# A change to a kernel

A Trainium2 kernel in raw Bass. Each change is traced through the code before it is run; then its result is given, and at the end why.

## The inputs

From the reference program:

~~~python
kernel_name = 'mk_adj_ffn_d1_adj_r2_3ab2ab'
~~~

The reference program's inputs, by name, type and shape:

~~~text
x: float32 [1354, 256]
adj: float32 [1354, 1354]
L0_gnn_weight: float32 [256, 256]
L0_gnn_bias: float32 [256]
L0_ffn_router_w: float32 [256, 8]
L0_ffn_router_b: float32 [8]
L0_ffn_w1: float32 [8, 256, 512]
L0_ffn_b1: float32 [8, 512]
L0_ffn_wg: float32 [8, 512, 512]
L0_ffn_bg: float32 [8, 512]
L0_ffn_wv: float32 [8, 512, 512]
L0_ffn_bv: float32 [8, 512]
L0_ffn_w2: float32 [8, 512, 256]
L0_ffn_b2: float32 [8, 256]
~~~

## The kernel

This version passes the check below. Parts that the changes do not touch are left out, as marked.

~~~python
from contextlib import ExitStack
import concourse.bass as bass
from concourse import mybir
F32 = mybir.dt.float32
F16 = mybir.dt.float16
I32 = mybir.dt.int32
U32 = mybir.dt.uint32
ALU = mybir.AluOpType
ACT = mybir.ActivationFunctionType
AX = mybir.AxisListType.X
EPS = 1e-5
P = 128
S_ADJ = 1024.0
S_W = 64.0
S_X = 2.0
def gnn_moe(nc, x, adj, gnn_w, gnn_b, router_w, router_b, w1, b1, wg, bg, wv, bv, w2, b2, out, rows_dram):
    N, D = x.shape
    E, _, H = w1.shape
    NT = -(-N // P)
    KD, KH = D // P, H // P
    ROW = D + E
    MAXT = (2 * N + E * P) // P
    LIN = MAXT + NT + 3
    C_W1, C_WG, C_WV, C_W2 = 0, KD * H, KD * H + KH * H, KD * H + 2 * KH * H
    C_END = C_W2 + KH * D
    HALF = C_WV
    PIECE = 1024
    assert C_END == 2 * HALF and HALF % PIECE == 0
    PIECES = C_END // PIECE
    CONV0 = 1
    SH = S_X * S_W
    SV = SH * S_W
    H_SB = 4.0 * S_X * S_W
    D_SC = S_ADJ ** -0.5
    OUT_STORES = 16 * NT
    X_PARTS = [(0, 4), (4, N // P)]
    LN_PARTS = [(0, 4), (4, NT)]
    def rows(t):
        return min(P, N - t * P)
    ctx = ExitStack()
    with ctx:
        def sb(name, shape, dt=F32):
            return ctx.enter_context(nc.sbuf_tensor(name, shape, dt))
        def sem(name):
            return ctx.enter_context(nc.semaphore(name))
        bank = [ctx.enter_context(nc.psum_tensor(f"bank{i}", [P, 512], F32)) for i in range(8)]
        ident = sb("ident", [P, P])
        before = sb("before", [P, P], F16)
        ones = sb("ones", [P, P], F16)
        iota_p = sb("iota_p", [P, P], F16)
        iota_s = sb("iota_s", [P, E * NT], F16)
        iota_e = sb("iota_e", [P, 2, E])
        token1 = sb("token1", [P, NT])
# ... lines 54 to 58 left out
        x_sb = sb("x_sb", [P, NT, D])
# ... lines 60 to 73 left out
        mv = sb("mv", [P, NT, 2])
        var1 = sb("var1", [P, NT])
        rstd1 = sb("rstd1", [P, NT])
        xn1 = sb("xn1", [P, 2, D])
        xnT1 = sb("xnT1", [P, 2, KD, NT * P], F16)
        h_sb = sb("h_sb", [P, NT, D])
        h_hi = sb("h_hi", [P, NT, D], F16)
# ... lines 81 to 86 left out
        mv2 = sb("mv2", [P, 2, 2])
        rstd2 = sb("rstd2", [P, 2])
        row = sb("row", [P, 4, ROW])
# ... lines 90 to 110 left out
        tiles_below = sb("tiles_below", [1, E, E])
        first = sb("first", [1, E])
        skip = sb("skip", [1, E - 1])
        passed = xn1[0:1].rearrange("p s d -> p (s d)")[:, 0:LIN * (E - 1)].rearrange("p (t e) -> p t e", e=E - 1)
        column = sb("column", [1, LIN])
        follows = sb("follows", [1, E // 2])
        parts = sb("parts", [1, E // 2])
# ... lines 118 to 122 left out
        dst = sb("dst", [P, E * NT], U32)
        dst_of = sb("dst_of", [P, LIN], U32)
# ... lines 125 to 128 left out
        gates = sb("gates", [P, LIN, E])
        y_out = sb("y_out", [P, D])
        arena = adj_split[:, 0].rearrange("p t n -> p (t n)")
        used = [0]
        def view(n, dt=F16):
            w = n * (2 if dt == F32 else 1)
            v = arena[:, used[0]:used[0] + w]
            used[0] += w
            return v.bitcast(F32) if dt == F32 else v
        xT_hi = view(KD * P).rearrange("p (k n) -> p k n", k=KD)
        xT_lo = view(KD * P).rearrange("p (k n) -> p k n", k=KD)
        hT_hi = view(KH * P).rearrange("p (k n) -> p k n", k=KH)
        hT_lo = view(KH * P).rearrange("p (k n) -> p k n", k=KH)
        silu = view(KH * P, F32).rearrange("p (k n) -> p k n", k=KH)
        gated = view(KH * P, F32).rearrange("p (k n) -> p k n", k=KH)
        y_sb = view(D, F32)
        landing = view(ROW, F32)
        xg = view(ROW, F32)
        gT_hi = view(KH * P).rearrange("p (k n) -> p k n", k=KH)
        gT_lo = view(KH * P).rearrange("p (k n) -> p k n", k=KH)
        x_in = [sem(f"x_in{n}") for n in range(3)]
# ... lines 150 to 154 left out
        row_out = [sem(f"row_out{s}") for s in range(4)]
        out_written = sem("out_written")
        summed = sem("summed")
        consts = sem("consts")
# ... lines 159 to 181 left out
        var_ready = sem("var_ready")
        rstd2_ready = sem("rstd2_ready")
        xn2_ready = sem("xn2_ready")
        xT2_psum = sem("xT2_psum")
        xT2_ready = sem("xT2_ready")
        score_psum = sem("score_psum")
        negm_ready = sem("negm_ready")
# ... lines 189 to 195 left out
        table_ready = sem("table_ready")
        src_ready = sem("src_ready")
        dst_ready = sem("dst_ready")
        w_zero = sem("w_zero")
# ... lines 200 to 202 left out
        first_copied = sem("first_copied")
        src_copied = sem("src_copied")
        dst_kept = sem("dst_kept")
        dst_copied = sem("dst_copied")
        gathered = sem("gathered")
        xg_ready = sem("xg_ready")
        xT_psum = sem("xT_psum")
        xhi_ready = sem("xhi_ready")
        x_ready = sem("x_ready")
        hid_psum = sem("hid_psum")
        hid_hi = sem("hid_hi")
# ... lines 214 to 221 left out
        y_ready = sem("y_ready")
        zero_ready = sem("zero_ready")
        block = ctx.enter_context(nc.Block())
        def expert_columns(buf, slot):
            v = buf[:, slot]
            return (v[:, C_W1:C_WG].rearrange("p (k n) -> p k n", k=KD), v[:, C_WG:C_WV].rearrange("p (k n) -> p k n", k=KH),
                    v[:, C_WV:C_W2].rearrange("p (k n) -> p k n", k=KH), v[:, C_W2:C_END].rearrange("p (k n) -> p k n", k=KH))
        def tiles_in_all(eng):
            return eng.value_load(table[0:1, E // 2:E // 2 + 1], min_val=E, max_val=MAXT)
        def expert_pair(eng, pair):
            word = eng.value_load(table[0:1, bass.ds(pair, 1)], min_val=0, max_val=(1 << 15) - 1)
            def field(value, least, most):
                return nc.s_assert_within(value, least, most, skip_runtime_bounds_check_because="the word was packed from such values")
            t0 = field(word & 63, 0, MAXT)
            n0 = field((word >> 6) & 15, 1, NT)
            n1 = field((word >> 10) & 15, 1, NT)
            t1 = nc.s_assert_within(t0 + n0, 1, MAXT, skip_runtime_bounds_check_because="all tiles together are MAXT at most")
            return [(0, 2 * pair, (2 * pair + (E - 1)) % E, t0, n0, t0 + 2),
                    (1, 2 * pair + 1, 2 * pair, t1, n1, (t1 + 2) * (word >> 14))]
# ... lines 241 to 251 left out
            def load_weights(e, g):
                if g == 0:
                    parts = ((w1, C_W1, C_WG), (wg, C_WG, C_WV))
                else:
                    parts = ((wv, C_WV, C_W2), (w2, C_W2, C_END))
                for src, a, b in parts:
                    v = src[bass.ds(e, 1)].rearrange("e (k p) n -> p (e k) n", p=P)
                    sp.dma_start(stage[:, a:b].rearrange("p (k n) -> p k n", k=v.shape[1]), v).then_inc(stage_in[g], 16)
# ... lines 260 to 278 left out
        def _(pool):
# ... lines 280 to 287 left out
            pool.iota(spare[:], [[1, 1]], base=N + 1, channel_multiplier=1, allow_small_or_imprecise_dtypes=True).then_inc(consts, 1)
            pool.memset(below[:], 1.0).then_inc(consts, 1)
            pool.memset(follows[:], float(1 << 14)).then_inc(consts, 1)
            pool.iota(tile_no[:], [[1, LIN]], base=0, channel_multiplier=0, allow_small_or_imprecise_dtypes=True).then_inc(consts, 1)
            pool.wait_ge(consts, 12)
            pool.affine_select(out=ident[:], in_=ident[:], compare_op=ALU.not_equal, fill=1.0, base=0,
                               pattern=[[-1, P]], channel_multiplier=1).then_inc(consts, 1)
            pool.affine_select(out=before[:], in_=ones[:], compare_op=ALU.is_gt, fill=0.0, base=0,
                               pattern=[[1, P]], channel_multiplier=-1).then_inc(consts, 1)
            pool.affine_select(out=below[:], in_=below[:], compare_op=ALU.is_gt, fill=0.0, base=0,
                               pattern=[[1, E], [-1, E]], channel_multiplier=0).then_inc(consts, 1)
            pool.memset(follows[:, E // 2 - 1:E // 2], 0.0).then_inc(consts, 1)
            for n, (a, b) in enumerate(LN_PARTS):
                pool.wait_ge(mv_ready, n + 1)
                pool.tensor_tensor(rstd1[:, a:b], var1[:, a:b], minus_half[:, a:b], ALU.pow).then_inc(rstd1_ready, 1)
                pool.wait_ge(rstd1_ready, n + 1)
                for t in range(a, b):
                    r = rows(t)
                    if t >= 2:
                        pool.wait_ge(xT1_psum, t - 1)
                    pool.tensor_scalar(xn1[0:r, t % 2, :], x_sb[0:r, t, :], mv[0:r, t, 0:1], rstd1[0:r, t:t + 1],
                                       ALU.subtract, ALU.mult).then_inc(xn1_ready, 1)
            for w in (w_hi, w_lo):
                pool.memset(w[:, 1, C_W2:C_END].bitcast(F32), 0.0).then_inc(w_zero, 1)
            pool.memset(gates[:, 0, :], 0.0).then_inc(w_zero, 1)
            pool.iota(dst_of[:, 0:1], [[1, 1]], base=N, channel_multiplier=1).then_inc(w_zero, 1)
            pool.wait_ge(zero_ready, 1)
            pool.dma_start(out[N:N + P, :], y_out[:]).then_inc(summed, 16)
# ... lines 316 to 318 left out
            def add_bias(t):
                r = rows(t)
                pool.tensor_tensor(x_sb[0:r, t, :], x_sb[0:r, t, :], gnn_b_sb[0:r, :], ALU.add).then_inc(xb_ready, 1)
# ... lines 322 to 338 left out
                                                 w_hi[:, 0, b:b + PIECE // 2], ALU.subtract)
                    if (a + PIECE) % HALF == 0:
                        ins.then_inc(w_ready, 1)
            def gather(to):
                pool.indirect_dma_start(out=to, out_offset=None, in_=rows_dram,
                                        in_offset=bass.IndirectOffsetOnAxis(ap=src_i[:, 0:1], axis=0)).then_inc(gathered, 16)
            def gather_column(c, copied, tile, count):
                pool.tensor_copy(src_i[:], src[:, bass.ds(c, 1)]).then_inc(copied, 1)
                pool.tensor_copy(dst_of[:, bass.ds(tile + 1, 1)], dst[:, bass.ds(c, 1)]).then_inc(dst_kept, 1)
                pool.wait_ge(table_ready, 1)
                pool.wait_ge(copied, count)
                gather(landing)
            def add_rows(tile1):
                pool.wait_ge(y_ready, tile1 + 1)
                pool.wait_ge(summed, 16 * tile1 + 16)
                pool.tensor_copy(dst_i[:], dst_of[:, bass.ds(tile1, 1)]).then_inc(dst_copied, 1)
                pool.wait_ge(table_ready, 1)
                pool.wait_ge(dst_copied, tile1 + 1)
                pool.indirect_dma_start(out=out, out_offset=bass.IndirectOffsetOnAxis(ap=dst_i[:, 0:1], axis=0),
                                        in_=y_out[:], in_offset=None, compute_op=ALU.add).then_inc(summed, 16)
            for s in range(4):
                pool.wait_ge(row_out[s], 16 * len(range(s, NT, 4)))
            pool.wait_ge(src_ready, 1)
            gather(xg)
            pool.wait_ge(dst_ready, 1)
            pool.tensor_copy(dst_of[:, 1:2], dst[:, 0:1]).then_inc(dst_kept, 1)
            pool.wait_ge(table_ready, 2)
            total = tiles_in_all(pool)
            c1 = pool.value_load(columns[0:1, 1:2], min_val=0, max_val=E * NT - 1)
            pool.wait_ge(gathered, 16)
            pool.tensor_copy(gates[:, 1, :], xg[:, D:ROW])
            gather_column(c1, first_copied, 1, 1)
            pool.wait_ge(w_zero, 4)
            pool.wait_ge(out_written, OUT_STORES)
            with pool.Fori(0, total) as i:
                left, kept = i + 1, i + 2
                pool.wait_ge(dst_kept, left)
                pool.wait_ge(gathered, 16 * i + 32)
                c = pool.value_load(columns[0:1, bass.ds(kept, 1)], min_val=0, max_val=E * NT - 1)
                pool.wait_ge(table_ready, 1)
                pool.wait_ge(xT_psum, left)
                pool.tensor_copy(xg[:, 0:D], landing[:, 0:D])
                pool.tensor_copy(gates[:, bass.ds(kept, 1), :], landing[:, D:ROW].unsqueeze(1)).then_inc(xg_ready, 1)
                pool.wait_ge(xg_ready, left)
                gather_column(c, src_copied, kept, left)
                add_rows(i)
            pool.wait_ge(dst_kept, total + 1)
            add_rows(total)
            pool.wait_ge(summed, 16 * total + 32)
            pool.wait_ge(gathered, 16 * total + 32)
        @block.scalar
        def _(act):
# ... lines 391 to 394 left out
            for n, b in enumerate((b1, bg, bv)):
                act.dma_start(bias_rows[n * E * KH:(n + 1) * E * KH, :], b.rearrange("e (k p) -> (e k) p", p=P)).then_inc(small_in, 16)
            act.wait_ge(gnn_w_in, 16)
            act.wait_ge(consts, 16)
            act.activation(gnn_w_hi[:], gnn_w_sb[:], ACT.Copy, scale=S_W).then_inc(gnn_w_scaled, 1)
            def adj_hi(j):
                r = rows(j)
                act.wait_ge(adj_in[j % 4], 16 * (j // 4 + 1))
                act.activation(adj_split[0:r, 0, j, :], adj_stage[j % 4][0:r, :], ACT.Copy, scale=S_ADJ).then_inc(adj_hi_ready, 1)
            def h_copy(t):
                r = rows(t)
                act.wait_ge(h_psum, t + 1)
                act.activation(h_sb[0:r, t, :], bank[t % 2][0:r, 0:D], ACT.Copy, scale=H_SB / SH).then_inc(h_ready, 1)
            def xT1_copy(t):
                r = rows(t)
                act.wait_ge(xT1_psum, t + 1)
                act.activation(xnT1[:, 0, :, t * P:t * P + r],
                               bank[2 + t % 2][:, 0:KD * P].rearrange("p (k n) -> p k n", k=KD)[:, :, 0:r],
                               ACT.Copy, scale=S_X).then_inc(xT1_hi, 1)
# ... lines 414 to 428 left out
            def weights_hi(slot, g, piece):
                a = g * HALF + piece * PIECE
                return act.activation(w_hi[:, slot, a:a + PIECE], stage[:, a:a + PIECE], ACT.Copy, scale=S_W)
            def xT2_copy(t):
                r, s = rows(t), t % 2
                act.wait_ge(xT2_psum, t + 1)
                act.activation(xnT2[:, s, :, 0:r], bank[2][:, 0:KD * P].rearrange("p (k n) -> p k n", k=KD)[:, :, 0:r],
                               ACT.Copy).then_inc(xT2_ready, 1)
            def exps(t):
                r, s = rows(t), t % 2
                act.wait_ge(negm_ready, t + 1)
                act.activation(ex[0:r, s, :], sc[0:r, s, :], ACT.Exp, bias=neg_m[0:r, s:s + 1],
                               accum_out=esum[0:r, s:s + 1]).then_inc(exp_ready, 1)
            for t in range(NT + 1):
                if t >= 1:
                    xT2_copy(t - 1)
                if CONV0 <= t < CONV0 + PIECES:
                    g, piece = divmod(t - CONV0, PIECES // 2)
                    a = (t - CONV0) * PIECE
                    if piece == 0:
                        act.wait_ge(stage_in[g], 32)
                    weights_hi(0, g, piece)
                    act.activation(stage[:, a:a + PIECE], stage[:, a:a + PIECE], ACT.Copy, scale=S_W).then_inc(w_hi_ready, 1)
                if t >= 1:
                    exps(t - 1)
            def x_hi(i):
                act.wait_ge(xT_psum, i + 1)
                act.activation(xT_hi, bank[7][:, 0:KD * P].rearrange("p (k n) -> p k n", k=KD), ACT.Copy,
                               scale=S_X).then_inc(xhi_ready, 1)
            def weights_hi_group(e, slot, g):
                act.wait_ge(stage_in[g], 32 * e + 64)
                for piece in range(HALF // PIECE):
                    weights_hi(slot, g, piece).then_inc(w_hi_ready, 1)
            def scaled_y(i, e):
                act.wait_ge(table_ready, 1)
                act.wait_ge(y_sb_ready, i + 1)
                act.wait_ge(summed, 16 * i + 16)
                act.activation(y_out[:], y_sb, ACT.Copy, scale=gates[:, bass.ds(i, 1), bass.ds(e, 1)]).then_inc(y_ready, 1)
            def hidden(i, slot):
                for half in range(2):
                    act.wait_ge(hid_psum, 2 * i + (half + 1))
                    for m in (2 * half, 2 * half + 1):
                        ins = act.activation(hT_hi[:, m, :], bank[half][:, (m % 2) * P:(m % 2 + 1) * P], ACT.Identity,
                                             bias=bias_of[:, slot, 0, m:m + 1])
                    ins.then_inc(hid_hi, 1)
                x_hi(i + 1)
            def gated_units(i, slot):
                for f in range(KH + 1):
                    if f < KH:
                        act.wait_ge(gv_psum, KH * i + (f + 1))
                        act.activation(silu[:, f, :], bank[2 + f][:, 0:P], ACT.Silu, scale=1.0 / SV,
                                       bias=bias_of[:, slot, 1, f:f + 1]).then_inc(silu_ready, 1)
                    if f >= 1:
                        act.wait_ge(gated_f32, KH * i + f)
                        act.activation(gT_hi[:, f - 1, :], gated[:, f - 1, :], ACT.Copy,
                                       scale=1.0 / SV).then_inc(gated_hi, 1)
            act.activation(warm[:], eps[:, 0:1], ACT.Silu)
            act.wait_ge(table_ready, 1)
            x_hi(0)
            with act.Fori(0, E // 2) as pair:
                for slot, e, e_before, t0, n, split_by in expert_pair(act, pair):
                    hidden(t0, slot)
# ... lines 491 to 508 left out
        def _(dve):
            links = [0]
            def mark(ins):
                links[0] += 1
                ins.then_inc(chain, 1)
                return links[0]
            def after(marked):
                dve.wait_ge(chain, marked)
# ... lines 517 to 538 left out
            def xT1_lo(t):
                r = rows(t)
                dve.wait_ge(xT1_hi, t + 1)
                dve.scalar_tensor_tensor(out=xnT1[:, 1, :, t * P:t * P + r],
                                         in0=bank[2 + t % 2][:, 0:KD * P].rearrange("p (k n) -> p k n", k=KD)[:, :, 0:r],
                                         scalar=S_X, in1=xnT1[:, 0, :, t * P:t * P + r],
                                         op0=ALU.mult, op1=ALU.subtract).then_inc(xT1_ready, 1)
# ... lines 546 to 570 left out
            def weights_lo(slot, g, piece):
                a = g * HALF + piece * PIECE
                return dve.scalar_tensor_tensor(out=w_lo[:, slot, a:a + PIECE], in0=stage[:, a:a + PIECE], scalar=S_W,
                                                in1=w_hi[:, slot, a:a + PIECE], op0=ALU.mult, op1=ALU.subtract)
            def residual(t):
                r, s = rows(t), t % 2
                dve.wait_ge(agg_psum, t + 1)
                dve.wait_ge(xb_ready, t + 1)
                dve.scalar_tensor_tensor(out=x_sb[0:r, t, :], in0=bank[s][0:r, 0:D], scalar=dinv_out[0:r, t:t + 1],
                                         in1=x_sb[0:r, t, :], op0=ALU.mult, op1=ALU.add).then_inc(x1_ready, 1)
            def normalise(t):
                r, s = rows(t), t % 2
                dve.wait_ge(rstd2_ready, t + 1)
                if t >= 4:
                    dve.wait_ge(row_out[t % 4], 16 * (t // 4))
                dve.tensor_scalar(row[0:r, t % 4, 0:D], x_sb[0:r, t, :], mv2[0:r, s, 0:1], rstd2[0:r, s:s + 1],
                                  ALU.subtract, ALU.mult).then_inc(xn2_ready, 1)
            def token_tiles(n, c, p):
                rc, sc_, rp, sp_ = rows(max(c, 0)), c % 2, rows(max(p, 0)), p % 2
# ... lines 590 to 649 left out
                    ins.then_inc(at_ready, 1)
                if c >= 0:
                    after(c6)
                    dve.scalar_tensor_tensor(out=row[0:rc, c % 4, D:ROW], in0=ex[0:rc, sc_, :], scalar=erec[0:rc, sc_:sc_ + 1],
                                             in1=mask[0:rc, c, :], op0=ALU.mult, op1=ALU.mult).then_inc(gate_ready, 1)
            dve.wait_ge(small_in, SMALL)
            dve.wait_ge(consts, 16)
            for t in range(NT):
                token_tiles(t, t - 1, t - 2)
            token_tiles(None, NT - 1, NT - 2)
# ... lines 660 to 693 left out
            a1 = mark(dve.tensor_tensor(column[:], column[:], tile_no[:], ALU.add))
            after(a1)
            dve.tensor_scalar(columns[:], column[:], float(E * NT - 1), None, ALU.min).then_inc(table_ready, 1)
            def x_lo(i):
                dve.wait_ge(xhi_ready, i + 1)
                dve.scalar_tensor_tensor(out=xT_lo, in0=bank[7][:, 0:KD * P].rearrange("p (k n) -> p k n", k=KD), scalar=S_X,
                                         in1=xT_hi, op0=ALU.mult, op1=ALU.subtract).then_inc(x_ready, 1)
            def weights_lo_group(e, slot, g):
                n = HALF // PIECE
                if g == 0:
                    after_e = nc.s_assert_within(e + 1, 1, E - 1, skip_runtime_bounds_check_because="it runs where an expert follows")
                    dve.tensor_copy(bias_of[:, slot], biases[:, :, bass.ds(after_e, 1), :].rearrange("p b e k -> p b (e k)"))
                for piece in range(n):
                    dve.wait_ge(w_hi_ready, 2 * n * e + (2 * n + g * n + piece + 1))
                    ins = weights_lo(slot, g, piece)
                ins.then_inc(w_ready, 1)
            def finish_y(i, e):
                dve.wait_ge(y_psum, i + 1)
                dve.scalar_tensor_tensor(out=y_sb, in0=bank[6][:, 0:D], scalar=1.0 / S_W,
                                         in1=b2_sb[:, bass.ds(e, 1), :].rearrange("p e d -> p (e d)"),
                                         op0=ALU.mult, op1=ALU.add).then_inc(y_sb_ready, 1)
            def hidden(i, slot, e_before):
                for half in range(2):
                    dve.wait_ge(hid_hi, 2 * i + (half + 1))
                    for m in (2 * half, 2 * half + 1):
                        ins = dve.scalar_tensor_tensor(out=hT_lo[:, m, :], in0=bank[half][:, (m % 2) * P:(m % 2 + 1) * P],
                                                       scalar=bias_of[:, slot, 0, m:m + 1], in1=hT_hi[:, m, :],
                                                       op0=ALU.add, op1=ALU.subtract)
                    ins.then_inc(hid_ready, 1)
                x_lo(i + 1)
                finish_y(i, e_before)
            def gated_units(i, slot):
                for f in range(KH + 1):
                    if f < KH:
                        dve.wait_ge(silu_ready, KH * i + (f + 1))
                        dve.scalar_tensor_tensor(out=gated[:, f, :], in0=bank[2 + f][:, P:2 * P], scalar=bias_of[:, slot, 2, f:f + 1],
                                                 in1=silu[:, f, :], op0=ALU.add, op1=ALU.mult).then_inc(gated_f32, 1)
                    if f >= 1:
                        dve.wait_ge(gated_hi, KH * i + f)
                        dve.scalar_tensor_tensor(out=gT_lo[:, f - 1, :], in0=gated[:, f - 1, :], scalar=1.0 / SV,
                                                 in1=gT_hi[:, f - 1, :], op0=ALU.mult, op1=ALU.subtract).then_inc(gated_ready, 1)
            x_lo(0)
            dve.wait_ge(b2_in, 16)
            with dve.Fori(0, E // 2) as pair:
                for slot, e, e_before, t0, n, split_by in expert_pair(dve, pair):
# ... lines 739 to 755 left out
        def _(pe):
            def three(o, a_hi, a_lo, b_hi, b_lo, start, stop):
                pe.matmul(o, a_hi, b_hi, start=start, stop=False, skip_group_check=True)
                pe.matmul(o, a_hi, b_lo, start=False, stop=False, skip_group_check=True)
                return pe.matmul(o, a_lo, b_hi, start=False, stop=stop, skip_group_check=True)
            pe.wait_ge(consts, 16)
            def xT1(t):
                r = rows(t)
                pe.wait_ge(xn1_ready, t + 1)
                if t >= 2:
                    pe.wait_ge(xT1_ready, t - 1)
                for k in range(KD):
                    ins = pe.transpose(bank[2 + t % 2][:, k * P:k * P + r], xn1[0:r, t % 2, k * P:(k + 1) * P], ident[0:r, 0:r])
                ins.then_inc(xT1_psum, 1)
            def h_rows(t):
                r = rows(t)
                pe.wait_ge(xT1_ready, t + 1)
                if t == 0:
                    pe.wait_ge(dve_consts, 1)
                if t >= 2:
                    pe.wait_ge(h_ready, t - 1)
                for k in range(KD):
                    ins = three(bank[t % 2][0:r, 0:D], xnT1[:, 0, k, t * P:t * P + r], xnT1[:, 1, k, t * P:t * P + r],
                                gnn_w_hi[:, k, :], gnn_w_lo[:, k, :], k == 0, k == KD - 1)
                ins.then_inc(h_psum, 1)
            def degrees(j):
                rj = rows(j)
                pe.wait_ge(adj_ready, j + 1)
                for t in range(NT):
                    r = rows(t)
                    for part in range(2):
                        ins = pe.matmul(bank[6][0:r, t:t + 1], adj_split[0:rj, part, j, t * P:t * P + r], ones[0:rj, 0:1],
                                        start=(j == 0 and t == 0 and part == 0), stop=(j == NT - 1 and part == 1), skip_group_check=True)
                return ins
# ... lines 790 to 815 left out
            def xT2(t):
                r, s = rows(t), t % 2
                pe.wait_ge(xn2_ready, t + 1)
                if t >= 1:
                    pe.wait_ge(xT2_ready, t)
                for k in range(KD):
                    ins = pe.transpose(bank[2][:, k * P:k * P + r], row[0:r, t % 4, k * P:(k + 1) * P], ident[0:r, 0:r])
                ins.then_inc(xT2_psum, 1)
            def score(t):
                r, s = rows(t), t % 2
                pe.wait_ge(xT2_ready, t + 1)
                if t >= 1:
                    pe.wait_ge(negm_ready, t)
                for k in range(KD):
                    ins = pe.matmul(bank[3][0:r, 0:E], xnT2[:, s, k, 0:r], router_w_sb[:, k, :], start=(k == 0), stop=(k == KD - 1))
                ins.then_inc(score_psum, 1)
            def ranks(t):
                r = rows(t)
                pe.wait_ge(mask_ready, t + 1)
                if t >= 1:
                    pe.wait_ge(at_ready, t)
                pe.matmul(bank[4][0:r, 0:E], before[0:r, 0:r], mask[0:r, t, :], start=True, stop=False)
                pe.matmul(bank[4][0:r, 0:E], ones[:, 0:r], seen[:, t, :], start=False, stop=True).then_inc(rank_psum, 1)
            def listing(t):
                r, s = rows(t), t % 2
                pe.wait_ge(at_ready, t + 1)
                for k in range(2):
                    ins = pe.matmul(bank[5][:, 0:E * NT], at_p[0:r, s, k, :], at_c[0:r, s, k, :],
                                    start=(t == 0 and k == 0), stop=(t == NT - 1 and k == 1), skip_group_check=True)
                ins.then_inc(list_psum, 1)
            def routing(t):
                score(t - 1)
                if t >= 2:
                    ranks(t - 2)
                if t >= 3:
                    listing(t - 3)
# ... lines 852 to 856 left out
            listing(NT - 2)
            listing(NT - 1)
            pe.matmul(bank[4][:, 0:E], ones[:, :], seen[:, NT, :], start=True, stop=True).then_inc(count_psum, 1)
            def xT(i, rows_there):
                pe.wait_ge(*rows_there)
                for k in range(KD):
                    ins = pe.transpose(bank[7][:, k * P:(k + 1) * P], xg[:, k * P:(k + 1) * P], ident[:, :])
                ins.then_inc(xT_psum, 1)
            pe.wait_ge(bias_ready, 1)
            pe.wait_ge(w_zero, 4)
            xT(0, (gathered, 16))
            pe.wait_ge(table_ready, 1)
            def output_layer(i, slot):
                w2_h, w2_l = expert_columns(w_hi, slot)[3], expert_columns(w_lo, slot)[3]
                for f in range(KH):
                    pe.wait_ge(gated_ready, KH * i + (f + 1))
                    ins = three(bank[6][:, 0:D], gT_hi[:, f, :], gT_lo[:, f, :], w2_h[:, f, :], w2_l[:, f, :],
                                f == 0, f == KH - 1)
                ins.then_inc(y_psum, 1)
            def expert_tile(i, e, slot, slot_before):
                w1_h, wg_h, wv_h, _ = expert_columns(w_hi, slot)
                w1_l, wg_l, wv_l, _ = expert_columns(w_lo, slot)
                pe.wait_ge(w_ready, 2 * e + 2)
                pe.wait_ge(x_ready, i + 1)
                for half in range(2):
                    for m in (2 * half, 2 * half + 1):
                        for k in range(KD):
                            c = slice(m * P, (m + 1) * P)
                            ins = three(bank[half][:, (m % 2) * P:(m % 2 + 1) * P], w1_h[:, k, c], w1_l[:, k, c],
                                        xT_hi[:, k, :], xT_lo[:, k, :], m % 2 == 0 and k == 0, k == KD - 1)
                    ins.then_inc(hid_psum, 1)
                xT(i + 1, (xg_ready, i + 1))
                output_layer(i, slot_before)
                def gate_value(f, k):
                    c = slice(f * P, (f + 1) * P)
                    three(bank[2 + f][:, 0:P], wg_h[:, k, c], wg_l[:, k, c], hT_hi[:, k, :], hT_lo[:, k, :], k == 0, k == KH - 1)
                    return three(bank[2 + f][:, P:2 * P], wv_h[:, k, c], wv_l[:, k, c], hT_hi[:, k, :], hT_lo[:, k, :],
                                 False, k == KH - 1)
# ... lines 895 to 911 left out
SMALL = 16 * 6
_INS = ["x", "adj", "L0_gnn_weight", "L0_gnn_bias", "L0_ffn_router_w", "L0_ffn_router_b", "L0_ffn_w1", "L0_ffn_b1",
        "L0_ffn_wg", "L0_ffn_bg", "L0_ffn_wv", "L0_ffn_bv", "L0_ffn_w2", "L0_ffn_b2"]
def kernel(**inputs):
# ... lines 916 to 921 left out
    for name in _INS:
        a = _np.ascontiguousarray(inputs[name])
        arrays[f"in_{name}"] = a
        args.append(nc.dram_tensor(f"in_{name}", a.shape, _mybir.dt.from_np(a.dtype), kind="ExternalInput").ap())
    n, d = inputs["x"].shape
    e = inputs["L0_ffn_b1"].shape[0]
    args.append(nc.dram_tensor("out", (n + P, d), _mybir.dt.float32, kind="ExternalOutput").ap())
    args.append(nc.dram_tensor("rows", (n, d + e), _mybir.dt.float32, kind="Internal").ap())
# ... lines 930 to 933 left out
~~~

## The check

Each version is built for the chip and then run in the instruction-level simulator with its race detector on. The run must end, and the outputs must be finite and agree with the reference within bounds. A version can fail by a data race, a semaphore race, a deadlock, NaN or inf, wrong values, a read of memory that it has not written, or a refusal by the build. The simulator fills memory that was never written with NaN and refuses most reads of bytes that still belong to an earlier tile. The race detector takes semaphore waits and drains, with what follows from them, as order. Queue order serves between TensorE's matmuls and transposes, except in the row-tile case below; on another engine it does not order a compute instruction's write after an earlier compute instruction's read, whatever the distance. It also counts as data races, when nothing orders them, two engines on one PSUM bank and 32-partition quadrant, reads included; two matmuls from different row tiles of one tiling mode into one bank and quadrant; and two Pool instructions in which different Q7 cores both read or both write the same 16 partitions, the cores being counted from each operand's start partition. A wait on an engine's compute instruction covers its earlier compute instructions. Most reads of SBUF or PSUM bytes last written under another tensor's name are refused, padding included.

## Change 1, to the kernel above

~~~diff
--- before.py
+++ after.py
@@ -12,7 +12,7 @@
 P = 128
 S_ADJ = 1024.0
 S_W = 64.0
-S_X = 2.0
+S_X = 1.0
 def gnn_moe(nc, x, adj, gnn_w, gnn_b, router_w, router_b, w1, b1, wg, bg, wv, bv, w2, b2, out, rows_dram):
     N, D = x.shape
     E, _, H = w1.shape
@@ -47,6 +47,7 @@
         ident = sb("ident", [P, P])
         before = sb("before", [P, P], F16)
         ones = sb("ones", [P, P], F16)
+        ident_half = sb("ident_half", [P, P], F16)
         iota_p = sb("iota_p", [P, P], F16)
         iota_s = sb("iota_s", [P, E * NT], F16)
         iota_e = sb("iota_e", [P, 2, E])
@@ -74,7 +75,7 @@
         mv = sb("mv", [P, NT, 2])
         var1 = sb("var1", [P, NT])
         rstd1 = sb("rstd1", [P, NT])
-        xn1 = sb("xn1", [P, 2, D])
+        xn = sb("xn", [P, 2, D])
         xnT1 = sb("xnT1", [P, 2, KD, NT * P], F16)
         h_sb = sb("h_sb", [P, NT, D])
         h_hi = sb("h_hi", [P, NT, D], F16)
@@ -111,7 +112,7 @@
         tiles_below = sb("tiles_below", [1, E, E])
         first = sb("first", [1, E])
         skip = sb("skip", [1, E - 1])
-        passed = xn1[0:1].rearrange("p s d -> p (s d)")[:, 0:LIN * (E - 1)].rearrange("p (t e) -> p t e", e=E - 1)
+        passed = xn[0:1].rearrange("p s d -> p (s d)")[:, 0:LIN * (E - 1)].rearrange("p (t e) -> p t e", e=E - 1)
         column = sb("column", [1, LIN])
         follows = sb("follows", [1, E // 2])
         parts = sb("parts", [1, E // 2])
@@ -135,15 +136,15 @@
             v = arena[:, used[0]:used[0] + w]
             used[0] += w
             return v.bitcast(F32) if dt == F32 else v
-        xT_hi = view(KD * P).rearrange("p (k n) -> p k n", k=KD)
-        xT_lo = view(KD * P).rearrange("p (k n) -> p k n", k=KD)
+        x_halves = view(2 * KD * P).rearrange("p (k n) -> p k n", n=P)
+        xT_hi, xT_lo = x_halves[:, 0:KD], x_halves[:, KD:2 * KD]
         hT_hi = view(KH * P).rearrange("p (k n) -> p k n", k=KH)
         hT_lo = view(KH * P).rearrange("p (k n) -> p k n", k=KH)
         silu = view(KH * P, F32).rearrange("p (k n) -> p k n", k=KH)
         gated = view(KH * P, F32).rearrange("p (k n) -> p k n", k=KH)
         y_sb = view(D, F32)
         landing = view(ROW, F32)
-        xg = view(ROW, F32)
+        xT_bank = bank[7][:, 0:KD * P].bitcast(F16).rearrange("p (k n) -> p k n", n=P)
         gT_hi = view(KH * P).rearrange("p (k n) -> p k n", k=KH)
         gT_lo = view(KH * P).rearrange("p (k n) -> p k n", k=KH)
         x_in = [sem(f"x_in{n}") for n in range(3)]
@@ -182,6 +183,7 @@
         var_ready = sem("var_ready")
         rstd2_ready = sem("rstd2_ready")
         xn2_ready = sem("xn2_ready")
+        row_hi = sem("row_hi")
         xT2_psum = sem("xT2_psum")
         xT2_ready = sem("xT2_ready")
         score_psum = sem("score_psum")
@@ -205,9 +207,7 @@
         dst_kept = sem("dst_kept")
         dst_copied = sem("dst_copied")
         gathered = sem("gathered")
-        xg_ready = sem("xg_ready")
         xT_psum = sem("xT_psum")
-        xhi_ready = sem("xhi_ready")
         x_ready = sem("x_ready")
         hid_psum = sem("hid_psum")
         hid_hi = sem("hid_hi")
@@ -222,6 +222,8 @@
         y_ready = sem("y_ready")
         zero_ready = sem("zero_ready")
         block = ctx.enter_context(nc.Block())
+        def halves(rows_f32):
+            return rows_f32[:, 0:D].bitcast(F16)
         def expert_columns(buf, slot):
             v = buf[:, slot]
             return (v[:, C_W1:C_WG].rearrange("p (k n) -> p k n", k=KD), v[:, C_WG:C_WV].rearrange("p (k n) -> p k n", k=KH),
@@ -294,6 +296,8 @@
                                pattern=[[-1, P]], channel_multiplier=1).then_inc(consts, 1)
             pool.affine_select(out=before[:], in_=ones[:], compare_op=ALU.is_gt, fill=0.0, base=0,
                                pattern=[[1, P]], channel_multiplier=-1).then_inc(consts, 1)
+            pool.affine_select(out=ident_half[:], in_=ones[:], compare_op=ALU.is_equal, fill=0.0, base=0,
+                               pattern=[[-1, P]], channel_multiplier=1).then_inc(consts, 1)
             pool.affine_select(out=below[:], in_=below[:], compare_op=ALU.is_gt, fill=0.0, base=0,
                                pattern=[[1, E], [-1, E]], channel_multiplier=0).then_inc(consts, 1)
             pool.memset(follows[:, E // 2 - 1:E // 2], 0.0).then_inc(consts, 1)
@@ -305,7 +309,7 @@
                     r = rows(t)
                     if t >= 2:
                         pool.wait_ge(xT1_psum, t - 1)
-                    pool.tensor_scalar(xn1[0:r, t % 2, :], x_sb[0:r, t, :], mv[0:r, t, 0:1], rstd1[0:r, t:t + 1],
+                    pool.tensor_scalar(xn[0:r, t % 2, :], x_sb[0:r, t, :], mv[0:r, t, 0:1], rstd1[0:r, t:t + 1],
                                        ALU.subtract, ALU.mult).then_inc(xn1_ready, 1)
             for w in (w_hi, w_lo):
                 pool.memset(w[:, 1, C_W2:C_END].bitcast(F32), 0.0).then_inc(w_zero, 1)
@@ -339,15 +343,17 @@
                                                  w_hi[:, 0, b:b + PIECE // 2], ALU.subtract)
                     if (a + PIECE) % HALF == 0:
                         ins.then_inc(w_ready, 1)
-            def gather(to):
-                pool.indirect_dma_start(out=to, out_offset=None, in_=rows_dram,
+            def gather():
+                pool.indirect_dma_start(out=landing, out_offset=None, in_=rows_dram,
                                         in_offset=bass.IndirectOffsetOnAxis(ap=src_i[:, 0:1], axis=0)).then_inc(gathered, 16)
-            def gather_column(c, copied, tile, count):
+            def next_tile(c, kept, copied, count, left):
+                pool.tensor_copy(gates[:, bass.ds(kept, 1), :], landing[:, D:ROW].unsqueeze(1))
+                pool.tensor_copy(dst_of[:, bass.ds(kept + 1, 1)], dst[:, bass.ds(c, 1)]).then_inc(dst_kept, 1)
                 pool.tensor_copy(src_i[:], src[:, bass.ds(c, 1)]).then_inc(copied, 1)
-                pool.tensor_copy(dst_of[:, bass.ds(tile + 1, 1)], dst[:, bass.ds(c, 1)]).then_inc(dst_kept, 1)
                 pool.wait_ge(table_ready, 1)
                 pool.wait_ge(copied, count)
-                gather(landing)
+                pool.wait_ge(xT_psum, left)
+                gather()
             def add_rows(tile1):
                 pool.wait_ge(y_ready, tile1 + 1)
                 pool.wait_ge(summed, 16 * tile1 + 16)
@@ -359,28 +365,22 @@
             for s in range(4):
                 pool.wait_ge(row_out[s], 16 * len(range(s, NT, 4)))
             pool.wait_ge(src_ready, 1)
-            gather(xg)
+            gather()
             pool.wait_ge(dst_ready, 1)
             pool.tensor_copy(dst_of[:, 1:2], dst[:, 0:1]).then_inc(dst_kept, 1)
             pool.wait_ge(table_ready, 2)
             total = tiles_in_all(pool)
             c1 = pool.value_load(columns[0:1, 1:2], min_val=0, max_val=E * NT - 1)
+            pool.wait_ge(w_zero, 4)
             pool.wait_ge(gathered, 16)
-            pool.tensor_copy(gates[:, 1, :], xg[:, D:ROW])
-            gather_column(c1, first_copied, 1, 1)
-            pool.wait_ge(w_zero, 4)
+            next_tile(c1, 1, first_copied, 1, 1)
             pool.wait_ge(out_written, OUT_STORES)
             with pool.Fori(0, total) as i:
-                left, kept = i + 1, i + 2
-                pool.wait_ge(dst_kept, left)
+                done, kept = i + 1, i + 2
+                pool.wait_ge(dst_kept, done)
                 pool.wait_ge(gathered, 16 * i + 32)
                 c = pool.value_load(columns[0:1, bass.ds(kept, 1)], min_val=0, max_val=E * NT - 1)
-                pool.wait_ge(table_ready, 1)
-                pool.wait_ge(xT_psum, left)
-                pool.tensor_copy(xg[:, 0:D], landing[:, 0:D])
-                pool.tensor_copy(gates[:, bass.ds(kept, 1), :], landing[:, D:ROW].unsqueeze(1)).then_inc(xg_ready, 1)
-                pool.wait_ge(xg_ready, left)
-                gather_column(c, src_copied, kept, left)
+                next_tile(c, kept, src_copied, done, kept)
                 add_rows(i)
             pool.wait_ge(dst_kept, total + 1)
             add_rows(total)
@@ -395,7 +395,7 @@
             for n, b in enumerate((b1, bg, bv)):
                 act.dma_start(bias_rows[n * E * KH:(n + 1) * E * KH, :], b.rearrange("e (k p) -> (e k) p", p=P)).then_inc(small_in, 16)
             act.wait_ge(gnn_w_in, 16)
-            act.wait_ge(consts, 16)
+            act.wait_ge(consts, 17)
             act.activation(gnn_w_hi[:], gnn_w_sb[:], ACT.Copy, scale=S_W).then_inc(gnn_w_scaled, 1)
             def adj_hi(j):
                 r = rows(j)
@@ -439,8 +439,15 @@
                 act.wait_ge(negm_ready, t + 1)
                 act.activation(ex[0:r, s, :], sc[0:r, s, :], ACT.Exp, bias=neg_m[0:r, s:s + 1],
                                accum_out=esum[0:r, s:s + 1]).then_inc(exp_ready, 1)
+            def row_halves(t):
+                r = rows(t)
+                act.wait_ge(xn2_ready, t + 1)
+                if t >= 4:
+                    act.wait_ge(row_out[t % 4], 16 * (t // 4))
+                act.activation(halves(row[0:r, t % 4, :])[:, 0:D], xn[0:r, t % 2, :], ACT.Copy, scale=S_X).then_inc(row_hi, 1)
             for t in range(NT + 1):
                 if t >= 1:
+                    row_halves(t - 1)
                     xT2_copy(t - 1)
                 if CONV0 <= t < CONV0 + PIECES:
                     g, piece = divmod(t - CONV0, PIECES // 2)
@@ -451,10 +458,9 @@
                     act.activation(stage[:, a:a + PIECE], stage[:, a:a + PIECE], ACT.Copy, scale=S_W).then_inc(w_hi_ready, 1)
                 if t >= 1:
                     exps(t - 1)
-            def x_hi(i):
+            def x_copy(i):
                 act.wait_ge(xT_psum, i + 1)
-                act.activation(xT_hi, bank[7][:, 0:KD * P].rearrange("p (k n) -> p k n", k=KD), ACT.Copy,
-                               scale=S_X).then_inc(xhi_ready, 1)
+                act.activation(x_halves, xT_bank, ACT.Copy).then_inc(x_ready, 1)
             def weights_hi_group(e, slot, g):
                 act.wait_ge(stage_in[g], 32 * e + 64)
                 for piece in range(HALF // PIECE):
@@ -471,7 +477,7 @@
                         ins = act.activation(hT_hi[:, m, :], bank[half][:, (m % 2) * P:(m % 2 + 1) * P], ACT.Identity,
                                              bias=bias_of[:, slot, 0, m:m + 1])
                     ins.then_inc(hid_hi, 1)
-                x_hi(i + 1)
+                x_copy(i + 1)
             def gated_units(i, slot):
                 for f in range(KH + 1):
                     if f < KH:
@@ -484,7 +490,7 @@
                                        scale=1.0 / SV).then_inc(gated_hi, 1)
             act.activation(warm[:], eps[:, 0:1], ACT.Silu)
             act.wait_ge(table_ready, 1)
-            x_hi(0)
+            x_copy(0)
             with act.Fori(0, E // 2) as pair:
                 for slot, e, e_before, t0, n, split_by in expert_pair(act, pair):
                     hidden(t0, slot)
@@ -581,9 +587,9 @@
             def normalise(t):
                 r, s = rows(t), t % 2
                 dve.wait_ge(rstd2_ready, t + 1)
-                if t >= 4:
-                    dve.wait_ge(row_out[t % 4], 16 * (t // 4))
-                dve.tensor_scalar(row[0:r, t % 4, 0:D], x_sb[0:r, t, :], mv2[0:r, s, 0:1], rstd2[0:r, s:s + 1],
+                if t >= 2:
+                    dve.wait_ge(xT2_psum, t - 1)
+                dve.tensor_scalar(xn[0:r, s, :], x_sb[0:r, t, :], mv2[0:r, s, 0:1], rstd2[0:r, s:s + 1],
                                   ALU.subtract, ALU.mult).then_inc(xn2_ready, 1)
             def token_tiles(n, c, p):
                 rc, sc_, rp, sp_ = rows(max(c, 0)), c % 2, rows(max(p, 0)), p % 2
@@ -650,10 +656,13 @@
                     ins.then_inc(at_ready, 1)
                 if c >= 0:
                     after(c6)
+                    dve.wait_ge(row_hi, c + 1)
+                    dve.scalar_tensor_tensor(out=halves(row[0:rc, c % 4, :])[:, D:2 * D], in0=xn[0:rc, sc_, :], scalar=S_X,
+                                             in1=halves(row[0:rc, c % 4, :])[:, 0:D], op0=ALU.mult, op1=ALU.subtract)
                     dve.scalar_tensor_tensor(out=row[0:rc, c % 4, D:ROW], in0=ex[0:rc, sc_, :], scalar=erec[0:rc, sc_:sc_ + 1],
                                              in1=mask[0:rc, c, :], op0=ALU.mult, op1=ALU.mult).then_inc(gate_ready, 1)
             dve.wait_ge(small_in, SMALL)
-            dve.wait_ge(consts, 16)
+            dve.wait_ge(consts, 17)
             for t in range(NT):
                 token_tiles(t, t - 1, t - 2)
             token_tiles(None, NT - 1, NT - 2)
@@ -694,10 +703,6 @@
             a1 = mark(dve.tensor_tensor(column[:], column[:], tile_no[:], ALU.add))
             after(a1)
             dve.tensor_scalar(columns[:], column[:], float(E * NT - 1), None, ALU.min).then_inc(table_ready, 1)
-            def x_lo(i):
-                dve.wait_ge(xhi_ready, i + 1)
-                dve.scalar_tensor_tensor(out=xT_lo, in0=bank[7][:, 0:KD * P].rearrange("p (k n) -> p k n", k=KD), scalar=S_X,
-                                         in1=xT_hi, op0=ALU.mult, op1=ALU.subtract).then_inc(x_ready, 1)
             def weights_lo_group(e, slot, g):
                 n = HALF // PIECE
                 if g == 0:
@@ -720,7 +725,6 @@
                                                        scalar=bias_of[:, slot, 0, m:m + 1], in1=hT_hi[:, m, :],
                                                        op0=ALU.add, op1=ALU.subtract)
                     ins.then_inc(hid_ready, 1)
-                x_lo(i + 1)
                 finish_y(i, e_before)
             def gated_units(i, slot):
                 for f in range(KH + 1):
@@ -732,7 +736,6 @@
                         dve.wait_ge(gated_hi, KH * i + f)
                         dve.scalar_tensor_tensor(out=gT_lo[:, f - 1, :], in0=gated[:, f - 1, :], scalar=1.0 / SV,
                                                  in1=gT_hi[:, f - 1, :], op0=ALU.mult, op1=ALU.subtract).then_inc(gated_ready, 1)
-            x_lo(0)
             dve.wait_ge(b2_in, 16)
             with dve.Fori(0, E // 2) as pair:
                 for slot, e, e_before, t0, n, split_by in expert_pair(dve, pair):
@@ -758,14 +761,14 @@
                 pe.matmul(o, a_hi, b_hi, start=start, stop=False, skip_group_check=True)
                 pe.matmul(o, a_hi, b_lo, start=False, stop=False, skip_group_check=True)
                 return pe.matmul(o, a_lo, b_hi, start=False, stop=stop, skip_group_check=True)
-            pe.wait_ge(consts, 16)
+            pe.wait_ge(consts, 17)
             def xT1(t):
                 r = rows(t)
                 pe.wait_ge(xn1_ready, t + 1)
                 if t >= 2:
                     pe.wait_ge(xT1_ready, t - 1)
                 for k in range(KD):
-                    ins = pe.transpose(bank[2 + t % 2][:, k * P:k * P + r], xn1[0:r, t % 2, k * P:(k + 1) * P], ident[0:r, 0:r])
+                    ins = pe.transpose(bank[2 + t % 2][:, k * P:k * P + r], xn[0:r, t % 2, k * P:(k + 1) * P], ident[0:r, 0:r])
                 ins.then_inc(xT1_psum, 1)
             def h_rows(t):
                 r = rows(t)
@@ -819,7 +822,7 @@
                 if t >= 1:
                     pe.wait_ge(xT2_ready, t)
                 for k in range(KD):
-                    ins = pe.transpose(bank[2][:, k * P:k * P + r], row[0:r, t % 4, k * P:(k + 1) * P], ident[0:r, 0:r])
+                    ins = pe.transpose(bank[2][:, k * P:k * P + r], xn[0:r, s, k * P:(k + 1) * P], ident[0:r, 0:r])
                 ins.then_inc(xT2_psum, 1)
             def score(t):
                 r, s = rows(t), t % 2
@@ -857,14 +860,16 @@
             listing(NT - 2)
             listing(NT - 1)
             pe.matmul(bank[4][:, 0:E], ones[:, :], seen[:, NT, :], start=True, stop=True).then_inc(count_psum, 1)
-            def xT(i, rows_there):
-                pe.wait_ge(*rows_there)
-                for k in range(KD):
-                    ins = pe.transpose(bank[7][:, k * P:(k + 1) * P], xg[:, k * P:(k + 1) * P], ident[:, :])
+            def xT(i):
+                pe.wait_ge(gathered, 16 * i + 16)
+                for part in range(2):
+                    for k in range(KD):
+                        a = part * D + k * P
+                        ins = pe.transpose(xT_bank[:, part * KD + k], halves(landing)[:, a:a + P], ident_half[:, :])
                 ins.then_inc(xT_psum, 1)
             pe.wait_ge(bias_ready, 1)
             pe.wait_ge(w_zero, 4)
-            xT(0, (gathered, 16))
+            xT(0)
             pe.wait_ge(table_ready, 1)
             def output_layer(i, slot):
                 w2_h, w2_l = expert_columns(w_hi, slot)[3], expert_columns(w_lo, slot)[3]
@@ -885,7 +890,7 @@
                             ins = three(bank[half][:, (m % 2) * P:(m % 2 + 1) * P], w1_h[:, k, c], w1_l[:, k, c],
                                         xT_hi[:, k, :], xT_lo[:, k, :], m % 2 == 0 and k == 0, k == KD - 1)
                     ins.then_inc(hid_psum, 1)
-                xT(i + 1, (xg_ready, i + 1))
+                xT(i + 1)
                 output_layer(i, slot_before)
                 def gate_value(f, k):
                     c = slice(f * P, (f + 1) * P)
~~~

### Trace

1. The hunks in order.
- `S_X` 2.0 → 1.0: SH, SV and H_SB follow; `H_SB / SH` stays 4.
- New F16 `ident_half`; `xn1` renamed `xn`, and `passed` aliases it.
- Arena: `x_halves` holds `xT_hi`/`xT_lo` in the same bytes; `xg` is gone; `xT_bank` is an F16 view of bank 7.
- Semaphores: `row_hi` added; `xg_ready` and `xhi_ready` removed.
- `halves()`: an F16 view of the first D floats, 2D elements.
- Pool: one more `consts` increment; `gather` always into `landing`; `next_tile` replaces `gather_column`.
- ACT: `consts` 17; `row_halves` writes the high half of `row`; `x_copy` replaces `x_hi`.
- DVE: `normalise` writes `xn[s]` and waits on `xT2_psum`; `token_tiles` writes the low half of `row`; `x_lo` removed.
- PE: `consts` 17; `xT1` and `xT2` read `xn`; `xT` does 2·KD F16 transposes from `landing`.

2. `consts`. There are 12 increments before `pool.wait_ge(consts, 12)`, then five (ident, before, ident_half, below, follows), which gives 17 and matches the three printed waits. `ones` is read after the wait for 12. Both operands of the new `affine_select` start at partition 0, so each Q7 core keeps its own 16 partitions. The `is_equal` test on partition minus column keeps 1 on the diagonal and fills 0 elsewhere. The identity is right.

3. `xn` is now a two-slot buffer in the second phase. `normalise(t)` writes slot t%2. There are three readers: PE `xT2(t)`, ACT `row_halves(t)`, and the DVE low-half op for c = t.
- PE: `dve.wait_ge(xT2_psum, t - 1)` means xT2(t-2) is complete. Closed.
- DVE: the low-half op for c = t-2 sits in call `token_tiles(t-1, t-2, ...)` and reads `xn[(t-2)%2]`. `normalise(t)` overwrites it in the next call. Queue order does not order this write after that read, so a wait is needed.
- The following gate op increments `gate_ready`. The old wait in `normalise`, on `row_out` for tile t-4, never reached tile t-2.
- `xT2_psum >= t-1`: xT2(t-2) waited on `xn2_ready >= t-1` (normalise(t-2), earlier than the low op) and on `xT2_ready >= t-2` (ACT copy of t-3). Neither reaches the low op of t-2.
- Remaining candidates include `rstd2_ready >= t+1` and the `after(...)` waits on `chain`. If call t marks an instruction issued after the low op and waits for it before `normalise(t)`, that wait covers the earlier DVE instructions. A round trip through Pool for `rstd2` does the same. Those lines of `token_tiles` are left out.
- The printed semaphore list has `var_ready` just before `rstd2_ready`, and `mv2`/`rstd2` are per-tile statistics of `x_sb[t]` after `residual(t)`. Their place inside the call is not shown, so this edge stays undecided.
- ACT: `row_halves(t-2)` is covered by `dve.wait_ge(row_hi, c + 1)` with c = t-2 in call t-1, which blocks DVE before call t. Closed.

4. First-phase use of `xn`. The first `normalise(0)` overwrites bytes read by `xT1`. `residual` waits on `agg_psum`, a later PE instruction than all of `xT1`, and `rstd2` of tile 0 depends on the residual. The later write through `passed` (partition 0 of `xn`) now follows reads by PE, ACT and DVE in the second phase. It depends on counts from `count_psum`, a PE matmul issued after `listing(NT - 1)` and so after all `xT2`. The exact waits are in left-out lines 660 to 693.

5. `row` slot t%4 against its store.
- t = 4: `act.wait_ge(row_out[0], 16)` holds `row_halves(4)` until tile 0 is stored.
- The DVE low and gate writes for c = 4 follow `row_hi >= 5`, which inherits that wait. The wait removed from `normalise` is thus replaced.
- The store's own wait is not printed. The gate columns are written by the op that increments `gate_ready`. The low op precedes it on DVE, and the high op precedes the low op through `row_hi`, so a wait on `gate_ready` covers all three writes.
- For r rows, all bytes [0, ROW) are written under the name `row`.

6. Deadlock in the second phase? ACT at loop t runs `row_halves(t-1)`, which needs `xn2_ready >= t`; the next op `xT2_copy(t-1)` already needed that through PE. `row_out` for tile t-5 needs gate(t-5), which needs `exps(t-5)`, earlier on ACT. DVE's `row_hi >= c+1` comes before `exps(c)` on ACT, which the gate op needs anyway. `xT2_psum >= t-1` is implied by work of tile t-2 already consumed in call t-1. No cycle appears.

7. Gather ring on `landing`. Gather g raises `gathered` to 16(g+1).
- Gather 0: `gathered` = 16. Pool copies `gates[:, 1]` from `landing`, and `xT(0)` reads it after `gathered >= 16`.
- Gather 1 waits `first_copied >= 1`. That increment sits on the third copy, so it covers the gates copy before it. It also waits `xT_psum >= 1`. The `src_i` overwrite follows `gathered >= 16`.
- i = 0: `gathered >= 32`, gates[2], `src_copied >= 1`, `xT_psum >= 2` (xT(1)), gather 2.
- i = total-1: waits `xT_psum >= total+1`, i.e. xT(total), issued by `expert_tile(total-1)`. The final count is 16·total+32, matching the closing wait.
- PE's wait for 16i+16: gather i+1 is not issued until xT(i) completes, so only one gather can meet it.
- Cycle test: xT(i+1) needs gather i+1, issued in trip i-1 before `add_rows(i-1)`. `add_rows(i-1)` needs y(i-1), produced after xT(i) on PE. No loop forms.

8. `dst_kept`. Two increments come before the loop (`dst_of[1]`, `dst_of[2]`), then one per trip, written at `kept + 1` as before. The counts are unchanged. `gates[kept]` lost `xg_ready`; ACT reads `gates[i]` in `scaled_y(i)` after `y_sb_ready`, which follows xT(i), gather i and the `copied` wait covering gates[i] (written one step before gather i). Ordered.

9. Bank 7 and `x_halves`. F16 transposes: the Trainium skill, "PSUM — Partial Sum Buffer", states that transposes write the input dtype uncast, and that aligned even runs land at their own addresses. Each run is 128 elements at a 256-byte offset. The total is KD·512 bytes, the same as before. `xT(i+1)` follows `x_ready >= i+1`, now from `x_copy(i)`, the only reader. `x_copy(i+1)` waits on `xT_psum >= i+2`, and xT(i+1) is queued after the hidden matmuls that read `x_halves`. Both directions are closed.

10. Values. Columns [0, D) of the F16 view hold the high part and [D, 2D) the low part; `xT_bank` index `part*KD + k` maps to `xT_hi`/`xT_lo`. The scale `S_X` is applied at the split rather than after the transpose, and SH and SV track it. Whether `rows_dram` or `row[0:D]` had other fp32 readers (the output residual) is not printed; the diff touches none. Halving the scale moves the low parts one bit nearer fp16 subnormals, a small loss.

11. Weighing. No fault is shown by the printed lines. The riskiest new access is `normalise(t)` writing `xn[s]` after DVE's own read in the low-half op two tiles back. A line that can close it is `dve.wait_ge(rstd2_ready, t + 1)`, or a `chain` wait earlier in the same call; a data race results if nothing orders the write after that read. The gather ring and bank 7 are closed by printed waits. The forecast is a pass, with a race as the main alternative.

Verdict before the run: it passes the check (chance of passing: 66 in 100).

### Result

The version passed the check.

## Why change 1 passed

A near version failed with a data race:

~~~text
PsumBankConflict: PSUM bank conflict (core 0): Activation READ(bank7) and the earlier DVE READ(bank7) both use PSUM bank 7, partitions 0-31, and nothing orders them: the earlier instruction is DVE instruction #352 and engine Activation is only synchronized with DVE instructions through #344.
Prior Instruction I-1668 : DVE TensorCopy wait:S[xT_psum]>=1 out=[dt.float16@adj_split_set+256:[[29788, 128], [1, 256]]] in=[dt.float16@bank7_set+256:[[1024, 128], [1, 256]]]  update:S[x_ready]++1
[cut]
~~~

From that version to this one (the hunks that bear on the fault; 4 others are left out):

~~~diff
--- before.py
+++ after.py
@@ -137,6 +137,6 @@
             used[0] += w
             return v.bitcast(F32) if dt == F32 else v
-        xT_hi = view(KD * P).rearrange("p (k n) -> p k n", k=KD)
-        xT_lo = view(KD * P).rearrange("p (k n) -> p k n", k=KD)
+        x_halves = view(2 * KD * P).rearrange("p (k n) -> p k n", n=P)
+        xT_hi, xT_lo = x_halves[:, 0:KD], x_halves[:, KD:2 * KD]
         hT_hi = view(KH * P).rearrange("p (k n) -> p k n", k=KH)
         hT_lo = view(KH * P).rearrange("p (k n) -> p k n", k=KH)
@@ -460,7 +459,7 @@
                 if t >= 1:
                     exps(t - 1)
-            def x_hi(i):
+            def x_copy(i):
                 act.wait_ge(xT_psum, i + 1)
-                act.activation(xT_hi, xT_bank[:, 0:KD], ACT.Copy).then_inc(xhi_ready, 1)
+                act.activation(x_halves, xT_bank, ACT.Copy).then_inc(x_ready, 1)
             def weights_hi_group(e, slot, g):
                 act.wait_ge(stage_in[g], 32 * e + 64)
@@ -492,5 +491,5 @@
             act.activation(warm[:], eps[:, 0:1], ACT.Silu)
             act.wait_ge(table_ready, 1)
-            x_hi(0)
+            x_copy(0)
             with act.Fori(0, E // 2) as pair:
                 for slot, e, e_before, t0, n, split_by in expert_pair(act, pair):
@@ -705,7 +704,4 @@
             after(a1)
             dve.tensor_scalar(columns[:], column[:], float(E * NT - 1), None, ALU.min).then_inc(table_ready, 1)
-            def x_lo(i):
-                dve.wait_ge(xT_psum, i + 1)
-                dve.tensor_copy(xT_lo, xT_bank[:, KD:2 * KD]).then_inc(x_ready, 1)
             def weights_lo_group(e, slot, g):
                 n = HALF // PIECE
@@ -742,5 +737,4 @@
                         dve.scalar_tensor_tensor(out=gT_lo[:, f - 1, :], in0=gated[:, f - 1, :], scalar=1.0 / SV,
                                                  in1=gT_hi[:, f - 1, :], op0=ALU.mult, op1=ALU.subtract).then_inc(gated_ready, 1)
-            x_lo(0)
             dve.wait_ge(b2_in, 16)
             with dve.Fori(0, E // 2) as pair:
~~~

The fragile place is the evacuation of bank 7, which now holds both F16 halves. The rule comes from the Trainium skill, "PSUM — Partial Sum Buffer": two engines on one bank and quadrant collide, reads against reads included, even on disjoint columns. The message agrees.

The near version split the copy. ScalarE read `xT_bank[:, 0:KD]` and VectorE ran `dve.tensor_copy(xT_lo, xT_bank[:, KD:2 * KD])`, each waiting only on `xT_psum`. The message's I-1668, a DVE TensorCopy with `xT_psum>=1` that updates `x_ready`, is `x_lo(0)`. The Activation read is likely `x_hi(0)`; the message is cut before naming it.

The original kernel also had two readers of bank 7, but there `x_lo` began with `dve.wait_ge(xhi_ready, i + 1)`, which put VectorE's read after ScalarE's.

The passing version covers `xT_hi` and `xT_lo`, which already lay next to each other in the arena, with one view, `x_halves`. One instruction, `act.activation(x_halves, xT_bank, ACT.Copy).then_inc(x_ready, 1)`, is then the single printed reader. TensorE is kept apart from it in both directions:
- `act.wait_ge(xT_psum, i + 1)` puts the read after the transposes.
- `pe.wait_ge(x_ready, i + 1)` stands before `xT(i + 1)` overwrites the bank.

The behaviour on the chip is not run.

The trace in hindsight. The forecast was right. Step 9 decided it with "`x_copy(i)`, the only reader", true of the printed lines, though it never tested two engines reading bank 7 and step 11 ranked that bank below `xn`.

Step 3 left open `normalise(t)` overwriting `xn[s]` after VectorE's low-half read. The pass shows the race detector found that pair ordered on this run; the ordering wait is not identified from the printed lines. The pass also settles step 10's doubts on values for these inputs.

Steps 2 (the first 12 `consts` increments), 3, 4, 5 (the store's wait) and 7 (`xT(total)`) rested partly on left-out lines.

To carry over. When a change rewrites how a PSUM bank is evacuated, list every engine that reads the bank and find the wait between each pair. A shared wait on the producer does not order two readers, even on disjoint columns.
